# A change to a kernel

A Trainium2 kernel in Tile for eight cores. Each change is traced through the code before it is run; then its result is given, and at the end why.

## The inputs

From the reference program:

~~~python
kernel_name = 'mk_xattn_ffn_d2_seqx_r4_e722a4'
~~~

The reference program's inputs, by name, type and shape, before any split over the cores:

~~~text
x: bfloat16 [4, 512, 512]
ctx_1024: bfloat16 [4, 512, 256]
fside_BxSx2_0: bfloat16 [4, 512, 2]
L0_xattn_Wq: bfloat16 [128, 256]
L0_xattn_bq: bfloat16 [128]
L0_xattn_Wk: bfloat16 [128, 256]
L0_xattn_bk: bfloat16 [128]
L0_ffn_router_weight: bfloat16 [512]
L0_ffn_router_bias: bfloat16 [1]
L0_ffn_w1: bfloat16 [512, 2048]
L0_ffn_b1: bfloat16 [2048]
L0_ffn_w2: bfloat16 [2048, 512]
L0_ffn_b2: bfloat16 [512]
L1_xattn_Wq: bfloat16 [512, 512]
L1_xattn_Wkv: bfloat16 [256, 1024]
L1_xattn_Wout: bfloat16 [512, 512]
L1_xattn_bout: bfloat16 [512]
L1_ffn_weight: bfloat16 [512, 512]
L1_ffn_bias: bfloat16 [512]
~~~

## The kernel

This version passes the check below.

~~~python
import numpy as np
import concourse.bass as bass
from concourse import mybir
from concourse.libnrt import PhysicalAddress, get_dma_mask_from_physical, logical_to_physical_core_id
A = mybir.AluOpType
F = mybir.ActivationFunctionType
AX = mybir.AxisListType
BF = mybir.dt.bfloat16
F32 = mybir.dt.float32
EPS = 1e-5
MAGIC = 12582912.0
def input_shard_spec():
    return {
        "x": (("core_a", "core_b"), "hbm", None),
        "ctx_1024": (("core_a", "core_b"), None, None),
        "fside_BxSx2_0": (("core_a", "core_b"), None, None),
    }
def route_to_rank0(arm, rank):
    base = arm.logical - arm.logical % 8
    dst = logical_to_physical_core_id(base, arm.node_id_4, trn_type="TRN2")
    src = logical_to_physical_core_id(base + rank, arm.node_id_4, trn_type="TRN2")
    return PhysicalAddress.from_phys(dst, node_id=arm.node_id_4), get_dma_mask_from_physical(src, dst)
def kernel(tc, ins, outs):
    nc = tc.nc
    out = outs[0]
    x_in = ins["x"][0]
    ctx_in = ins["ctx_1024"][0]
    pos_in = ins["fside_BxSx2_0"][0]
    bf_np = mybir.dt.np(BF)
    ident_np = np.eye(128, dtype=np.float32).astype(bf_np)
    freqs = 10000.0 ** (-np.arange(4, dtype=np.float64) / 4.0) / (2.0 * np.pi)
    f8 = np.repeat(freqs, 2)
    sgn = np.tile(np.array([-1.0, 1.0]), 4)
    cst = np.zeros((128, 36), np.float32)
    cst[:, 0:16] = np.tile(f8 * sgn, 2)[None]
    cst[:, 16:32] = np.tile(f8, 2)[None]
    for i in range(4):
        cst[:, 32 + i] = (np.arange(128) // 16) % 4 == i
    ident_d = nc.inline_tensor(ident_np, name="ident_c")
    cst_d = nc.inline_tensor(cst, name="cst_c")
    pid = nc.vector.partition_id()
    ENG = mybir.EngineType
    with (
        tc.sbuf_pool(name="sb", bufs=1) as sb,
        tc.sbuf_pool(name="wk", bufs=2) as wk,
        tc.sbuf_pool(name="pt", bufs=3) as ptp,
        tc.psum_pool(name="lg", bufs=2) as lgp,
        tc.psum_pool(name="mm", bufs=3) as mmp,
        tc.psum_pool(name="avp", bufs=1) as avp,
    ):
        def mm_ps(dt=F32):
            return mmp.tile([128, 512] if dt == F32 else [128, 1024], dt, name="mm")
        def lg_ps():
            return lgp.tile([128, 1024], F32, name="lg")
        def vcopy(d, s):
            nc.vector.tensor_copy(d, s)
        def acopy(d, s):
            nc.scalar.copy(d, s)
        cstt = sb.tile([128, 36], F32, name="cstt")
        pos = sb.tile([128, 4, 2], BF, name="pos")
        ident = sb.tile([128, 128], BF, name="ident")
        ctx_sb = sb.tile([128, 4, 256], BF, name="ctx_sb")
        wqk = sb.tile([128, 2, 256], BF, name="wqk")
        bqk = sb.tile([128, 2], BF, name="bqk")
        x_sb = sb.tile([128, 2, 512], BF, name="x_sb")
        wkv = sb.tile([128, 2, 1024], BF, name="wkv")
        w1 = sb.tile([128, 4, 2048], BF, name="w1")
        b1r = sb.tile([16, 128], BF, name="b1r")
        bc = sb.tile([128, 4, 512], BF, name="bc")
        rb = sb.tile([128, 1], BF, name="rb")
        w2 = sb.tile([128, 16, 512], BF, name="w2")
        wq1 = sb.tile([128, 4, 512], BF, name="wq1")
        wl = sb.tile([128, 4, 512], BF, name="wl")
        wout = sb.tile([128, 4, 512], BF, name="wout")
        every = [sb.tile([128, 2, 8, 256], BF, name=f"every{t}") for t in range(2)]
        mine = [sb.tile([128, 512], BF, name=f"mine{t}") for t in range(2)]
        ov = out.rearrange("b (h t p) d -> p t (b h) d", h=2, t=2)
        with (tc.collective(replica_groups=[list(range(8))], shared_outs=[every[0][:], every[1][:]], sems=4) as cc,
              tc.manual_schedule(engines={ENG.PE, ENG.Activation, ENG.SP, ENG.DVE, ENG.Pool})):
            nc.sync.dma_start(out=ctx_sb[:], in_=ctx_in.rearrange("(k p) c -> p k c", p=128))
            nc.scalar.dma_start(out=ident[:], in_=ident_d[:, :])
            nc.scalar.dma_start(out=wqk[:, 1, :], in_=ins["L0_xattn_Wk"][:, :])
            nc.sync.dma_start(out=wqk[:, 0, :], in_=ins["L0_xattn_Wq"][:, :])
            nc.scalar.dma_start(out=pos[:], in_=pos_in.rearrange("(k p) c -> p k c", p=128))
            nc.scalar.dma_start(out=cstt[:], in_=cst_d[:, :])
            nc.scalar.preload_act_table(F.Exp)
            nc.gpsimd.dma_start(out=bqk[:, 1:2], in_=ins["L0_xattn_bk"][:].unsqueeze(1))
            nc.gpsimd.dma_start(out=bqk[:, 0:1], in_=ins["L0_xattn_bq"][:].unsqueeze(1))
            nc.sync.dma_start(out=wkv[:, :, 512:1024], in_=ins["L1_xattn_Wkv"].rearrange("(k p) c -> p k c", p=128)[:, :, 512:1024])
            nc.sync.dma_start(out=x_sb[:], in_=x_in.rearrange("(t p) d -> p t d", p=128))
            nc.sync.dma_start(out=wkv[:, :, 0:512], in_=ins["L1_xattn_Wkv"].rearrange("(k p) c -> p k c", p=128)[:, :, 0:512])
            nc.gpsimd.dma_start(out=b1r[:], in_=ins["L0_ffn_b1"].rearrange("(j p) -> j p", p=128))
            nc.gpsimd.dma_start(out=rb[:], in_=ins["L0_ffn_router_bias"][:].partition_broadcast(128))
            nc.gpsimd.dma_start(out=bc[:, 3, :], in_=ins["L0_ffn_router_weight"][:].partition_broadcast(128))
            for k in range(4):
                nc.sync.dma_start(out=w1[:, k, :], in_=ins["L0_ffn_w1"][k * 128:(k + 1) * 128, :])
            nc.sync.dma_start(out=bc[:, 0, :], in_=ins["L0_ffn_b2"][:].partition_broadcast(128))
            for k in range(4):
                nc.sync.dma_start(out=w2[:, 4 * k:4 * k + 4, :], in_=ins["L0_ffn_w2"][k * 512:(k + 1) * 512, :].rearrange("(k p) c -> p k c", p=128))
            nc.sync.dma_start(out=wq1[:], in_=ins["L1_xattn_Wq"].rearrange("(k p) c -> p k c", p=128))
            nc.sync.dma_start(out=bc[:, 1, :], in_=ins["L1_xattn_bout"][:].partition_broadcast(128))
            nc.sync.dma_start(out=wl[:], in_=ins["L1_ffn_weight"].rearrange("(k p) c -> p k c", p=128))
            nc.sync.dma_start(out=wout[:], in_=ins["L1_xattn_Wout"].rearrange("(k p) c -> p k c", p=128))
            nc.sync.dma_start(out=bc[:, 2, :], in_=ins["L1_ffn_bias"][:].partition_broadcast(128))
            neghalf = sb.tile([128, 1], F32, name="neghalf")
            nc.vector.memset(neghalf[:], -0.5)
            ones_f = sb.tile([128, 128], F32, name="ones_f")
            nc.vector.memset(ones_f[:], 1.0 / (512.0 * 512.0))
            vp = sb.tile([128, 4, 32, 18], BF, name="vp")
            nc.gpsimd.memset(vp[:, :, :, 16:18], 1.0)
            def transpose_to(ps, srcs, o=0):
                for i, s in enumerate(srcs):
                    nc.tensor.transpose(ps[:, o + i * 128:o + (i + 1) * 128], s, ident[:])
            def ln_st(pieces, tag):
                n = len(pieces)
                st = wk.tile([128, n, 6], F32, name="st_" + tag)
                for i, s in enumerate(pieces):
                    nc.vector.bn_stats(st[:, i, :], s)
                return st, tag
            def ln_ag(st, tag):
                mv = wk.tile([128, 2], F32, name="mv_" + tag)
                rs = wk.tile([128, 1], F32, name="rs_" + tag)
                nm = wk.tile([128, 1], F32, name="nm_" + tag)
                nc.vector.bn_aggr(mv[:], st[:])
                nc.vector.tensor_scalar_add(mv[:, 1:2], mv[:, 1:2], EPS)
                nc.gpsimd.tensor_tensor(rs[:], mv[:, 1:2], neghalf[:], op=A.pow)
                return mv, rs, nm
            def ln_s(pieces, tag):
                return ln_ag(*ln_st(pieces, tag))
            def ln_f(mv, rs, nm):
                nc.vector.tensor_scalar(nm[:], mv[:, 0:1], rs[:], -1.0, op0=A.mult, op1=A.mult)
                return rs, nm
            def ln_a(pieces, tag):
                return ln_f(*ln_s(pieces, tag))
            def ln_h(src, rs, nm, h, act=True):
                nc.vector.tensor_scalar(h[:, 0:256], src[:, 0:256], rs[:], nm[:], op0=A.mult, op1=A.add)
                if act:
                    nc.scalar.activation(h[:, 256:512], src[:, 256:512], F.Identity, bias=nm[:], scale=rs[:])
                else:
                    nc.vector.tensor_scalar(h[:, 256:512], src[:, 256:512], rs[:], nm[:], op0=A.mult, op1=A.add)
            def ln_t(h, hT, act=True):
                hTf = hT.rearrange("p a b -> p (a b)")
                if not act:
                    ps = mm_ps(BF)
                    transpose_to(ps, [h[:, i * 128:(i + 1) * 128] for i in range(4)])
                    vcopy(hTf, ps[:, 0:512])
                    return
                for o in range(2):
                    ps = mm_ps(BF)
                    transpose_to(ps, [h[:, (2 * o + i) * 128:(2 * o + i + 1) * 128] for i in range(2)])
                    (acopy if o else vcopy)(hTf[:, 256 * o:256 * o + 256], ps[:, 0:256])
            def ln_b(src, rs, nm, h, hT, act=True):
                ln_h(src, rs, nm, h, act)
                ln_t(h, hT, act)
            ctxT = sb.tile([128, 2, 512], BF, name="ctxT")
            wqkT = sb.tile([128, 4, 128], BF, name="wqkT")
            for j in range(2):
                ps = mm_ps(BF)
                transpose_to(ps, [ctx_sb[:, k, j * 128:(j + 1) * 128] for k in range(4)])
                (vcopy if j == 0 else acopy)(ctxT[:, j, :], ps[:, 0:512])
            wps = mm_ps(BF)
            transpose_to(wps, [wqk[:, 1, j * 128:(j + 1) * 128] for j in range(2)])
            vcopy(wqkT[:, 2:4, :].rearrange("p a b -> p (a b)"), wps[:, 0:256])
            posf = sb.tile([128, 4, 2], F32, name="posf")
            ang = sb.tile([128, 4, 2, 16], F32, name="ang")
            kk = sb.tile([128, 4, 2, 16], F32, name="kk")
            sc = sb.tile([128, 4, 2, 16], BF, name="sc")
            scq = sb.tile([128, 2, 2, 16], BF, name="scq")
            bqkf = sb.tile([128, 2], F32, name="bqkf")
            nc.vector.tensor_copy(bqkf[:], bqk[:])
            h0 = sb.tile([128, 2, 512], BF, name="h0")
            h0T = sb.tile([128, 2, 4, 128], BF, name="h0T")
            qkT = sb.tile([128, 2, 512], BF, name="qkT")
            for i in (1, 0):
                ps = mm_ps()
                for j in range(2):
                    nc.tensor.matmul(ps[:], lhsT=wqkT[:, 2 * i + j, :], rhs=ctxT[:, j, :], start=j == 0, stop=j == 1)
                if i == 1:
                    nc.vector.tensor_scalar(qkT[:, i, :], ps[:], bqkf[:, i:i + 1], None, op0=A.add)
                    wps = mm_ps(BF)
                    transpose_to(wps, [wqk[:, 0, j * 128:(j + 1) * 128] for j in range(2)])
                    acopy(wqkT[:, 0:2, :].rearrange("p a b -> p (a b)"), wps[:, 0:256])
                else:
                    nc.scalar.activation(qkT[:, i, :], ps[:], F.Identity, bias=bqkf[:, i:i + 1])
            kraw = sb.tile([128, 4, 512], BF, name="kraw")
            kro = sb.tile([128, 4, 512], BF, name="kro")
            ksw = sb.tile([128, 4, 512], BF, name="ksw")
            kr = sb.tile([128, 4, 512], BF, name="kr")
            def kv_mm(ps, k, v):
                for j in range(2):
                    nc.tensor.matmul(ps, lhsT=ctxT[:, j, k * 128:(k + 1) * 128], rhs=wkv[:, j, 512 * v:512 * v + 512], start=j == 0, stop=j == 1)
            def v_ev(ps, k, eng):
                (vcopy if eng else acopy)(vp[:, k, :, 0:16], ps.rearrange("p (h e) -> p h e", h=32))
            def k_ev(ps, k):
                nc.scalar.copy(kraw[:, k, :], ps)
            def rope(eng, dst, sw, src, cs):
                n = src.shape[1]
                eng[0].tensor_tensor(dst, src, cs[:, 0, :].unsqueeze(1).to_broadcast([128, n, 16]), op=A.mult)
                s4 = src.rearrange("p h (a b) -> p h a b", b=2)
                w4 = sw.rearrange("p h (a b) -> p h a b", b=2)
                c4 = cs[:, 1, :].rearrange("p (a b) -> p a b", b=2)
                for b in range(2):
                    eng[1].tensor_tensor(w4[:, :, :, b], s4[:, :, :, 1 - b], c4[:, :, b].unsqueeze(1).to_broadcast([128, n, 8]), op=A.mult)
            def k_rope(k):
                v = lambda a: a.rearrange("p (h e) -> p h e", h=32)
                rope((nc.vector, nc.gpsimd), v(kro[:, k, :]), v(ksw[:, k, :]), v(kraw[:, k, :]), sc[:, k])
                nc.vector.tensor_tensor(kro[:, k, :], kro[:, k, :], ksw[:, k, :], op=A.add)
            def k_T(k, eng):
                ps = mm_ps(BF)
                transpose_to(ps, [kro[:, k, c * 128:(c + 1) * 128] for c in range(4)])
                (vcopy if eng else acopy)(kr[:, :, k * 128:(k + 1) * 128], ps[:, 0:512].rearrange("p (c n) -> p c n", c=4))
            attT = sb.tile([128, 4, 512], BF, name="attT")
            en = [lg_ps() for _ in range(2)]
            eps_ = [en[m // 2][:, 512 * (m % 2):512 * (m % 2) + 512] for m in range(4)]
            v0 = mm_ps()
            kv_mm(v0[:], 0, 1)
            en.append(None)
            for m in range(4):
                nc.tensor.matmul(eps_[m], lhsT=qkT[:, 0, m * 128:(m + 1) * 128], rhs=qkT[:, 1, :], start=True, stop=True)
            ats = [sb.tile([128, 512], BF, name=f"at{m}") for m in range(4)]
            nms = [wk.tile([128, 1], F32, name=f"nm{m}") for m in range(4)]
            sms = [wk.tile([128, 1], F32, name=f"sm{m}") for m in range(4)]
            xps = [None, None]
            atp = [None] * 4
            def at_max(m):
                nc.vector.tensor_reduce(nms[m][:], eps_[m], axis=AX.X, op=A.max, negate=True)
            def at_exp(m):
                nc.scalar.activation(ats[m][:], eps_[m], F.Exp, bias=nms[m][:], accum_out=sms[m][:])
            def at_norm(m):
                nc.vector.reciprocal(sms[m][:], sms[m][:])
                nc.vector.tensor_scalar_mul(ats[m][:], ats[m][:], sms[m][:])
            def at_T(m):
                atp[m] = mm_ps(BF)
                transpose_to(atp[m], [ats[m][:, n * 128:(n + 1) * 128] for n in range(4)])
            def at_copy(m, eng):
                (vcopy if eng else acopy)(attT[:, :, m * 128:(m + 1) * 128], atp[m][:, 0:512].rearrange("p (a b) -> p a b", a=4))
            def h0_apply(t):
                nc.vector.tensor_scalar(h0[:, t, :], x_sb[:, t, :], l0[t][1][:], l0[t][2][:], op0=A.mult, op1=A.add)
            def h0_T(t):
                ps = mm_ps(BF)
                transpose_to(ps, [h0[:, t, i * 128:(i + 1) * 128] for i in range(4)])
                acopy(h0T[:, t].rearrange("p a b -> p (a b)"), ps[:, 0:512])
            def x1_id(t):
                xps[t] = avp.tile([128, 512], F32, name="av") if t == 0 else mm_ps()
                nc.tensor.matmul(xps[t][:], lhsT=ident[:], rhs=x_sb[:, t, :], start=True, stop=False, skip_group_check=True)
            def x1_mm(m, t):
                for n in range(4):
                    nc.tensor.matmul(xps[t][:, m * 128:(m + 1) * 128], lhsT=h0T[:, t, n, :], rhs=attT[:, n, m * 128:(m + 1) * 128],
                                     start=False, stop=n == 3, skip_group_check=True)
            b1c = sb.tile([128, 16], F32, name="b1c")
            l0 = [ln_s([x_sb[:, t, :]], "l0") for t in range(2)]
            nc.gpsimd.tensor_copy(posf[:], pos[:])
            for s in range(2):
                nc.gpsimd.tensor_tensor(
                    ang[:, :, s].rearrange("p c (a b) -> p c a b", a=2),
                    cstt[:, 16 - 16 * s:32 - 16 * s].rearrange("p (a b) -> p a b", a=2).unsqueeze(1).to_broadcast([128, 4, 2, 8]),
                    posf[:].unsqueeze(3).to_broadcast([128, 4, 2, 8]), op=A.mult)
            nc.gpsimd.tensor_scalar(ang[:, :, 0, :], ang[:, :, 0, :], 0.25, None, op0=A.add)
            nc.gpsimd.tensor_scalar(kk[:], ang[:], MAGIC, -MAGIC, op0=A.add, op1=A.add)
            nc.gpsimd.tensor_tensor(ang[:], ang[:], kk[:], op=A.subtract)
            at_max(0)
            ln_f(*l0[0])
            h0_apply(0)
            v_ev(v0[:], 0, 0)
            at_exp(0)
            at_max(1)
            h0_T(0)
            at_exp(1)
            bps = mm_ps(BF)
            nc.tensor.transpose(bps[:, 0:16], b1r[:], ident[0:16, 0:16])
            at_norm(0)
            at_max(2)
            at_norm(1)
            x1_id(0)
            at_T(0)
            at_exp(2)
            vps = lg_ps()
            for i in range(2):
                kv_mm(vps[:, 512 * i:512 * i + 512], 1 + i, 1)
            at_max(3)
            nc.vector.tensor_copy(b1c[:], bps[:, 0:16])
            at_copy(0, 0)
            at_T(1)
            at_copy(1, 1)
            ln_f(*l0[1])
            at_exp(3)
            v_ev(vps[:, 0:512], 1, 0)
            h0_apply(1)
            at_norm(2)
            x1_mm(0, 0)
            at_T(2)
            at_copy(2, 0)
            h0_T(1)
            x1_mm(1, 0)
            at_norm(3)
            at_T(3)
            at_copy(3, 1)
            v_ev(vps[:, 512:1024], 2, 0)
            x1_mm(2, 0)
            x1_id(1)
            x1_mm(0, 1)
            x1_mm(1, 1)
            x1_mm(3, 0)
            x1_mm(2, 1)
            x1_mm(3, 1)
            nc.scalar.activation(sc[:], ang[:], F.Sin, scale=2.0 * np.pi * 0.9999998)
            nc.scalar.preload_act_table(F.Gelu_apprx_tanh)
            h1 = sb.tile([128, 2, 512], BF, name="h1")
            h1T = sb.tile([128, 2, 4, 128], BF, name="h1T")
            s1 = sb.tile([128, 2, 512], F32, name="s1")
            sig = sb.tile([128, 2], F32, name="sig")
            st1 = [ln_st([xps[t][:, 0:256], xps[t][:, 256:512]], "l1") for t in range(1)]
            l1 = [ln_ag(*st1[0])]
            st1.append(ln_st([xps[1][:, 0:256], xps[1][:, 256:512]], "l1"))
            kps = lg_ps()
            for i in range(2):
                kv_mm(kps[:, 512 * i:512 * i + 512], i, 0)
            ln_f(*l1[0])
            ln_b(xps[0][:], l1[0][1], l1[0][2], h1[:, 0, :], h1T[:, 0])
            l1.append(ln_ag(*st1[1]))
            k_ev(kps[:, 0:512], 0)
            k_ev(kps[:, 512:1024], 1)
            nc.vector.tensor_copy(scq[:], sc[:, bass.ds((pid & 1) * 2, 2)])
            x2 = sb.tile([128, 2, 512], F32, name="x2")
            x2b = sb.tile([128, 2, 512], BF, name="x2b")
            h2 = sb.tile([128, 2, 512], BF, name="h2")
            h2T = sb.tile([128, 2, 4, 128], BF, name="h2T")
            gT = sb.tile([128, 2, 16, 128], BF, name="gT")
            def ffn1(t, q):
                ps = mm_ps() if q == 2 else lgp.tile([128, 512], F32, name="lg")
                for jj in range(4):
                    f = 4 * q + jj
                    for k in range(4):
                        nc.tensor.matmul(ps[:, jj * 128:jj * 128 + 128], lhsT=w1[:, k, f * 128:(f + 1) * 128], rhs=h1T[:, t, k, :],
                                         start=k == 0, stop=k == 3, skip_group_check=True)
                for jj in range(4):
                    f = 4 * q + jj
                    nc.scalar.activation(gT[:, t, f, :], ps[:, jj * 128:jj * 128 + 128], F.Gelu_apprx_tanh, bias=b1c[:, f:f + 1])
            hbs = [wk.tile([128, 1], F32, name=f"hb{t}") for t in range(2)]
            def router(t):
                sco = wk.tile([128, 1], F32, name="sco")
                junk = wk.tile([128, 512], BF, name="junk")
                nc.vector.scalar_tensor_tensor(junk[:], h1[:, t, :], 1.0, bc[:, 3, :], op0=A.mult, op1=A.mult, accum_out=sco[:])
                nc.vector.tensor_scalar(hbs[t][:], sco[:], rb[:], 0.5, op0=A.add, op1=A.mult)
                nc.scalar.activation(hbs[t][:], hbs[t][:], F.Tanh)
            def resid(t):
                nc.vector.tensor_tensor(s1[:, t, :], xps[t][:], h1[:, t, :], op=A.add)
                nc.vector.tensor_scalar(sig[:, t:t + 1], hbs[t][:], 0.5, 0.5, op0=A.mult, op1=A.add)
                nc.vector.scalar_tensor_tensor(s1[:, t, :], bc[:, 0, :], sig[:, t:t + 1], s1[:, t, :], op0=A.mult, op1=A.add)
            ps2 = {}
            def ffn2_mm(t, hh, f0, f1):
                if f0 == 0:
                    ps2[t, hh] = mm_ps()
                cs = slice(256 * hh, 256 * hh + 256)
                for f in range(f0, f1):
                    nc.tensor.matmul(ps2[t, hh][:, 0:256], lhsT=gT[:, t, f, :], rhs=w2[:, f, cs], start=f == 0, stop=f == 15)
            def ffn2_out(t, hh):
                cs = slice(256 * hh, 256 * hh + 256)
                nc.vector.scalar_tensor_tensor(x2[:, t, cs], ps2[t, hh][:, 0:256], sig[:, t:t + 1], s1[:, t, cs], op0=A.mult, op1=A.add)
            qm = sb.tile([128, 2, 4, 4, 128], BF, name="qm")
            qro = sb.tile([128, 2, 512], BF, name="qro")
            qsw = sb.tile([128, 2, 512], BF, name="qsw")
            absum = sb.tile([128, 4], F32, name="absum")
            abs1 = sb.tile([128, 1], F32, name="abs1")
            wsc = sb.tile([128, 3], F32, name="wsc")
            wg = sb.tile([128, 4, 512], BF, name="wg")
            wn = sb.tile([128, 4, 512], BF, name="wn")
            def tern_a(k):
                nc.vector.tensor_reduce(absum[:, k:k + 1], wl[:, k, :], axis=AX.X, op=A.add, apply_absolute_value=True)
            def tern_b():
                sc_ps = mm_ps()
                nc.vector.tensor_reduce(abs1[:], absum[:], axis=AX.X, op=A.add)
                nc.tensor.matmul(sc_ps[:, 0:1], lhsT=ones_f[:], rhs=abs1[:], start=True, stop=True)
                nc.vector.tensor_scalar(wsc[:, 0:1], sc_ps[:, 0:1], -1.0, None, op0=A.mult)
                nc.vector.tensor_scalar(wsc[:, 1:2], sc_ps[:, 0:1], 1e-10, 0.5, op0=A.add, op1=A.mult)
                nc.vector.tensor_scalar(wsc[:, 2:3], sc_ps[:, 0:1], 1e-10, -0.5, op0=A.add, op1=A.mult)
            def tern_c(k):
                nc.vector.tensor_scalar(wg[:, k, :], wl[:, k, :], wsc[:, 1:2], None, op0=A.is_gt)
                nc.vector.scalar_tensor_tensor(wn[:, k, :], wl[:, k, :], wsc[:, 2:3], wg[:, k, :], op0=A.is_lt, op1=A.subtract)
            attn = sb.tile([128, 2, 512], BF, name="attn")
            aT = sb.tile([128, 2, 4, 128], BF, name="aT")
            qps = {}
            qps = [None, None]
            def q_mm(t, c0, c1):
                if c0 == 0:
                    qps[t] = mm_ps()
                cs = slice(128 * c0, 128 * c1)
                for k in range(4):
                    nc.tensor.matmul(qps[t][:, cs], lhsT=h2T[:, t, k, :], rhs=wq1[:, k, cs], start=k == 0, stop=k == 3, skip_group_check=True)
            def q_rope(t, c0, c1):
                v = lambda a: a[:, 128 * c0:128 * c1].rearrange("p (h e) -> p h e", e=16)
                rope((nc.vector, nc.vector), v(qro[:, t, :]), v(qsw[:, t, :]), v(qps[t][:]), scq[:, t])
                cs = slice(128 * c0, 128 * c1)
                nc.vector.tensor_tensor(qro[:, t, cs], qro[:, t, cs], qsw[:, t, cs], op=A.add)
            def q_T(t, c, both=False):
                ps = mm_ps(BF)
                transpose_to(ps, [qro[:, t, c * 128:(c + 1) * 128]])
                for i in range(4):
                    m = cstt[:, 32 + i:33 + i]
                    if both and i % 2:
                        nc.scalar.mul(qm[:, t, c, i, :], ps[:, 0:128], m)
                    else:
                        nc.vector.tensor_scalar_mul(qm[:, t, c, i, :], ps[:, 0:128], m)
            router(0)
            ffn1(0, 0)
            ln_f(*l1[1])
            ln_h(xps[1][:], l1[1][1], l1[1][2], h1[:, 1, :])
            ffn1(0, 1)
            ln_t(h1[:, 1, :], h1T[:, 1])
            k_rope(0)
            router(1)
            resid(0)
            ffn1(0, 2)
            resid(1)
            ffn1(0, 3)
            k_rope(1)
            def k_new(k):
                ps = mm_ps()
                kv_mm(ps[:], k, 0)
                k_ev(ps[:], k)
            k_new(2)
            tern_a(0)
            ffn2_mm(0, 0, 0, 16)
            ffn2_out(0, 0)
            k_new(3)
            k_rope(2)
            ffn2_mm(0, 1, 0, 16)
            tern_a(1)
            ffn2_out(0, 1)
            l2 = ln_s([x2[:, 0, 0:256], x2[:, 0, 256:512]], "l2")
            ps = mm_ps()
            kv_mm(ps[:], 3, 1)
            v_ev(ps[:], 3, 0)
            k_T(0, 1)
            ffn1(1, 0)
            ln_f(*l2)
            ln_h(x2[:, 0, :], l2[1], l2[2], h2[:, 0, :])
            k_rope(3)
            k_T(1, 1)
            ffn1(1, 1)
            ln_t(h2[:, 0, :], h2T[:, 0])
            tern_a(2)
            tern_a(3)
            ffn1(1, 2)
            q_mm(0, 0, 1)
            k_T(2, 1)
            q_rope(0, 0, 1)
            ffn1(1, 3)
            q_T(0, 0)
            nc.scalar.preload_act_table(F.Exp)
            nc.gpsimd.tensor_tensor(x2b[:, 0, :], x2[:, 0, :], bc[:, 1, :], op=A.add)
            k_T(3, 1)
            q_mm(0, 1, 4)
            q_rope(0, 1, 4)
            units = [(t, c, kc) for t in range(2) for c in range(4) for kc in range(4)]
            lgs = {}
            avs = {}
            pTs = {}
            def logits(u):
                t, c, kc = units[u]
                lg = lg_ps()
                for g in range(2):
                    nc.tensor.matmul(lg[:, 512 * g:512 * g + 512], lhsT=kr[64 * g:64 * g + 64, c, kc * 128:(kc + 1) * 128],
                                     rhs=qm[64 * g:64 * g + 64, t, c, :, :].rearrange("p i n -> p (i n)"), start=True, stop=True)
                lgs[u] = lg
            def expo(u):
                pT = ptp.tile([128, 8, 128], BF, name="pT")
                nc.scalar.activation(pT[:].rearrange("p a b -> p (a b)"), lgs[u][:], F.Exp, scale=0.25)
                pTs[u] = pT
            def av_mm(u):
                t, c, kc = units[u]
                if kc == 0:
                    avs[t, c] = avp.tile([128, 8, 64], F32, name="av")
                av = avs[t, c]
                for hl in range(8):
                    nc.tensor.matmul(av[:, hl, 0:17], lhsT=pTs[u][:, hl, :], rhs=vp[:, kc, 8 * c + hl, 0:17],
                                     start=kc == 0 and hl == 0, stop=kc == 3, skip_group_check=True)
                if kc == 3:
                    rden = wk.tile([128, 8], F32, name="rden")
                    nc.vector.reciprocal(rden[:], av[:, :, 16])
                    nc.vector.tensor_tensor(attn[:, t, c * 128:(c + 1) * 128].rearrange("p (h e) -> p h e", h=8), av[:, :, 0:16],
                                            rden[:].unsqueeze(2).to_broadcast([128, 8, 16]), op=A.mult)
            def a_T(t, cs):
                ps = mm_ps(BF)
                transpose_to(ps, [attn[:, t, c * 128:(c + 1) * 128] for c in cs])
                vcopy(aT[:, t, cs[0]:cs[-1] + 1, :].rearrange("p a b -> p (a b)"), ps[:, 0:128 * len(cs)])
            wT = sb.tile([128, 4, 512], BF, name="wT")
            def tern_d(i):
                ps = mm_ps(BF)
                transpose_to(ps, [wn[:, o, i * 128:(i + 1) * 128] for o in range(4)])
                vcopy(wT[:, i, :], ps[:, 0:512])
            x3b = sb.tile([128, 2, 512], F32, name="x3b")
            h3 = sb.tile([128, 2, 512], BF, name="h3")
            h3T = sb.tile([128, 2, 4, 128], BF, name="h3T")
            ops = {}
            def out_mm(t, cs):
                if t not in ops:
                    ops[t] = mm_ps()
                    nc.tensor.matmul(ops[t][:], lhsT=ident[:], rhs=x2b[:, t, :], start=True, stop=False)
                for c in cs:
                    nc.tensor.matmul(ops[t][:], lhsT=aT[:, t, c, :], rhs=wout[:, c, :], start=False, stop=c == 3)
            l3 = {}
            def tail_ln(t):
                l3[t] = ln_s([ops[t][:]], "l3")
            def tail_h(t, act):
                ln_f(*l3[t])
                ln_h(ops[t][:], l3[t][1], l3[t][2], h3[:, t, :], act)
            def tail_T(t, act):
                ln_t(h3[:, t, :], h3T[:, t], act)
            def x3_bias(t):
                nc.vector.tensor_tensor(x3b[:, t, :], ops[t][:], bc[:, 2, :], op=A.add)
            fps = {}
            def fin_mm(t, hh):
                fps[t, hh] = mm_ps()
                cs = slice(256 * hh, 256 * hh + 256)
                for i in range(4):
                    nc.tensor.matmul(fps[t, hh][:, 0:256], lhsT=h3T[:, t, i, :], rhs=wT[:, i, cs], start=i == 0, stop=i == 3)
                nc.vector.scalar_tensor_tensor(mine[t][:, cs], fps[t, hh][:, 0:256], wsc[:, 0:1], x3b[:, t, cs], op0=A.mult, op1=A.add)
            def gather(t):
                for arm in tc.SwitchCoreId([mybir.EngineType.Pool, mybir.EngineType.SP]):
                    rank = arm.logical % 8
                    dst, mask = route_to_rank0(arm, rank)
                    for hh in range(2):
                        cs = slice(256 * hh, 256 * hh + 256)
                        sem = cc.sems[2 * t + hh]
                        if rank:
                            cc.remote_dma(every[t][:, hh, rank, :], mine[t][:, cs], remote_sem=sem,
                                          pid=dst.pnc, routing_id=dst.rid, dma_engine_mask=mask)
                        else:
                            if hh == 0:
                                cc.wait_entry_barrier(synchronizes=[every[t][:]])
                            total = sum(bin(route_to_rank0(arm, r)[1]).count("1") for r in range(1, 8))
                            nc.sync.dma_start(out=ov[:, t, 0, cs], in_=mine[t][:, cs])
                            cc.wait_inc(sem, total, acquire=[every[t][:, hh]])
                            nc.sync.dma_start(out=ov[:, t, 1:8, cs], in_=every[t][:, hh, 1:8, :])
            L = lambda f, *a: (lambda: f(*a))
            l2b = {}
            def ln2_a():
                l2b[1] = ln_s([x2[:, 1, 0:256], x2[:, 1, 256:512]], "l2")
            def ln2_c():
                ln_t(h2[:, 1, :], h2T[:, 1], False)
            def ln2_b():
                ln_f(*l2b[1])
                ln_h(x2[:, 1, :], l2b[1][1], l2b[1][2], h2[:, 1, :], False)
                nc.gpsimd.tensor_tensor(x2b[:, 1, :], x2[:, 1, :], bc[:, 1, :], op=A.add)
            def tern_h(i, a):
                if a == 0:
                    tps[i] = mm_ps(BF)
                transpose_to(tps[i], [wn[:, o, i * 128:(i + 1) * 128] for o in (2 * a, 2 * a + 1)], 256 * a)
                if a == 1:
                    vcopy(wT[:, i, :], tps[i][:, 0:512])
            tps = {}
            fill = {
                0: [L(q_T, 0, 1), L(ffn2_mm, 1, 0, 8, 12)],
                1: [L(ffn2_mm, 1, 0, 12, 16), L(ffn2_out, 1, 0)],
                2: [L(ffn2_mm, 1, 1, 0, 5)],
                3: [L(ffn2_mm, 1, 1, 5, 10), L(q_T, 0, 2)],
                4: [L(ffn2_mm, 1, 1, 10, 16), L(ffn2_out, 1, 1), L(ln2_a)],
                5: [L(tern_b)],
                6: [L(ln2_b)],
                7: [L(q_T, 0, 3)],
                8: [L(ln2_c)],
                9: [L(a_T, 0, [0])],
                10: [L(q_mm, 1, 0, 1), L(q_mm, 1, 1, 2), L(q_rope, 1, 0, 1)],
                11: [L(q_mm, 1, 2, 4), L(q_rope, 1, 1, 4)],
                12: [L(q_T, 1, 0)],
                13: [L(q_T, 1, 1)],
                14: [L(a_T, 0, [1, 2])],
                15: [L(tern_c, 0)],
                16: [L(q_T, 1, 2)],
                17: [L(a_T, 0, [3]), L(tern_c, 1)],
                18: [L(out_mm, 0, [0])],
                19: [L(out_mm, 0, [1, 2]), L(tern_c, 2)],
                20: [L(out_mm, 0, [3]), L(tail_ln, 0), L(tern_c, 3)],
                21: [L(tern_h, 0, 0), L(tern_h, 0, 1)],
                22: [L(tail_h, 0, False), L(q_T, 1, 3)],
                23: [L(tern_h, 1, 0), L(tern_h, 1, 1)],
                24: [L(tern_h, 2, 0), L(tern_h, 2, 1)],
                25: [L(tail_T, 0, False), L(x3_bias, 0)],
                26: [L(tern_h, 3, 0), L(tern_h, 3, 1)],
                27: [L(fin_mm, 0, 0)],
                28: [L(fin_mm, 0, 1), L(gather, 0)],
                29: [L(a_T, 1, [0, 1, 2])],
                30: [L(out_mm, 1, [0, 1])],
                31: [L(out_mm, 1, [2])],
            }
            n = len(units)
            logits(0)
            ffn2_mm(1, 0, 0, 4)
            logits(1)
            ffn2_mm(1, 0, 4, 8)
            for u in range(n):
                expo(u)
                if u + 2 < n:
                    logits(u + 2)
                av_mm(u)
                for f in fill.get(u, []):
                    f()
            a_T(1, [3])
            out_mm(1, [3])
            tail_ln(1)
            tail_h(1, True)
            tail_T(1, True)
            x3_bias(1)
            fin_mm(1, 0)
            fin_mm(1, 1)
            gather(1)
~~~

## The check

Each version is built for the chip and then run in the instruction-level simulator with its race detector on. The run must end, and the outputs must be finite and agree with the reference within bounds. A version can fail by a data race, a semaphore race, a deadlock, NaN or inf, wrong values, a read of memory that it has not written, or a refusal by the build. The simulator fills memory that was never written with NaN and refuses most reads of bytes that still belong to an earlier tile. Tile gives a tile its slot at its first write; tiles of one tag take their slots in the order in which the code first writes them, while other ready work may be reordered; a deadlock over slots is found when the kernel is built.

## Change 1, to the kernel above

~~~diff
--- before.py
+++ after.py
@@ -9,6 +9,7 @@
 F32 = mybir.dt.float32
 EPS = 1e-5
 MAGIC = 12582912.0
+GUARD = 0.97 * (60.0 * 4.0) ** 2
 def input_shard_spec():
     return {
         "x": (("core_a", "core_b"), "hbm", None),
@@ -201,6 +202,11 @@
                 c4 = cs[:, 1, :].rearrange("p (a b) -> p a b", b=2)
                 for b in range(2):
                     eng[1].tensor_tensor(w4[:, :, :, b], s4[:, :, :, 1 - b], c4[:, :, b].unsqueeze(1).to_broadcast([128, n, 8]), op=A.mult)
+            gmax = {}
+            def guard_k(k):
+                gmax[k] = guard_n2(n2k[:, k:k + 1], kraw[:, k, :])
+            def guard_q(t):
+                gmax[4 + t] = guard_n2(n2[:, 1:2], qro[:, t, :])
             def k_rope(k):
                 v = lambda a: a.rearrange("p (h e) -> p h e", h=32)
                 rope((nc.vector, nc.gpsimd), v(kro[:, k, :]), v(ksw[:, k, :]), v(kraw[:, k, :]), sc[:, k])
@@ -209,6 +215,20 @@
                 ps = mm_ps(BF)
                 transpose_to(ps, [kro[:, k, c * 128:(c + 1) * 128] for c in range(4)])
                 (vcopy if eng else acopy)(kr[:, :, k * 128:(k + 1) * 128], ps[:, 0:512].rearrange("p (c n) -> p c n", c=4))
+            n2k = sb.tile([128, 4], F32, name="n2k")
+            n2 = sb.tile([128, 2], F32, name="n2")
+            n2b = sb.tile([128, 2], BF, name="n2b")
+            g1 = sb.tile([1, 2], F32, name="g1")
+            safe = [sb.tile([1, 1], mybir.dt.int32, name=f"safe{t}") for t in range(2)]
+            def guard_n2(dst, src):
+                sq = wk.tile([128, 32, 16], F32, name="sq")
+                hn = wk.tile([128, 32, 1], F32, name=f"hn{len(gmax)}")
+                nc.gpsimd.tensor_tensor(sq[:].rearrange("p h e -> p (h e)"), src, src, op=A.mult)
+                n = 8
+                while n:
+                    nc.gpsimd.tensor_tensor(sq[:, :, 0:n] if n > 1 else hn[:], sq[:, :, 0:n], sq[:, :, n:2 * n], op=A.add)
+                    n //= 2
+                return lambda: nc.vector.tensor_reduce(dst, hn[:, :, 0], axis=AX.X, op=A.max)
             attT = sb.tile([128, 4, 512], BF, name="attT")
             en = [lg_ps() for _ in range(2)]
             eps_ = [en[m // 2][:, 512 * (m % 2):512 * (m % 2) + 512] for m in range(4)]
@@ -368,14 +388,16 @@
             def tern_a(k):
                 nc.vector.tensor_reduce(absum[:, k:k + 1], wl[:, k, :], axis=AX.X, op=A.add, apply_absolute_value=True)
             def tern_b():
+                nc.vector.tensor_reduce(abs1[:], absum[:], axis=AX.X, op=A.add)
+            def tern_s():
                 sc_ps = mm_ps()
-                nc.vector.tensor_reduce(abs1[:], absum[:], axis=AX.X, op=A.add)
                 nc.tensor.matmul(sc_ps[:, 0:1], lhsT=ones_f[:], rhs=abs1[:], start=True, stop=True)
                 nc.vector.tensor_scalar(wsc[:, 0:1], sc_ps[:, 0:1], -1.0, None, op0=A.mult)
                 nc.vector.tensor_scalar(wsc[:, 1:2], sc_ps[:, 0:1], 1e-10, 0.5, op0=A.add, op1=A.mult)
                 nc.vector.tensor_scalar(wsc[:, 2:3], sc_ps[:, 0:1], 1e-10, -0.5, op0=A.add, op1=A.mult)
+            def tern_g(k):
+                nc.gpsimd.tensor_scalar(wg[:, k, :], wl[:, k, :], wsc[:, 1:2], None, op0=A.is_gt)
             def tern_c(k):
-                nc.vector.tensor_scalar(wg[:, k, :], wl[:, k, :], wsc[:, 1:2], None, op0=A.is_gt)
                 nc.vector.scalar_tensor_tensor(wn[:, k, :], wl[:, k, :], wsc[:, 2:3], wg[:, k, :], op0=A.is_lt, op1=A.subtract)
             attn = sb.tile([128, 2, 512], BF, name="attn")
             aT = sb.tile([128, 2, 4, 128], BF, name="aT")
@@ -392,15 +414,17 @@
                 rope((nc.vector, nc.vector), v(qro[:, t, :]), v(qsw[:, t, :]), v(qps[t][:]), scq[:, t])
                 cs = slice(128 * c0, 128 * c1)
                 nc.vector.tensor_tensor(qro[:, t, cs], qro[:, t, cs], qsw[:, t, cs], op=A.add)
-            def q_T(t, c, both=False):
+            def q_T(t, c):
                 ps = mm_ps(BF)
                 transpose_to(ps, [qro[:, t, c * 128:(c + 1) * 128]])
-                for i in range(4):
-                    m = cstt[:, 32 + i:33 + i]
-                    if both and i % 2:
-                        nc.scalar.mul(qm[:, t, c, i, :], ps[:, 0:128], m)
-                    else:
-                        nc.vector.tensor_scalar_mul(qm[:, t, c, i, :], ps[:, 0:128], m)
+                if t == 0 and c == 0:
+                    for i in range(4):
+                        nc.vector.tensor_scalar_mul(qm[:, t, c, i, :], ps[:, 0:128], cstt[:, 32 + i:33 + i])
+                else:
+                    qT = wk.tile([128, 128], BF, name="qT")
+                    vcopy(qT[:], ps[:, 0:128])
+                    nc.gpsimd.tensor_tensor(qm[:, t, c], qT[:].unsqueeze(1).to_broadcast([128, 4, 128]),
+                                            cstt[:, 32:36].unsqueeze(2).to_broadcast([128, 4, 128]), op=A.mult)
             router(0)
             ffn1(0, 0)
             ln_f(*l1[1])
@@ -414,6 +438,7 @@
             resid(1)
             ffn1(0, 3)
             k_rope(1)
+            guard_k(0)
             def k_new(k):
                 ps = mm_ps()
                 kv_mm(ps[:], k, 0)
@@ -424,6 +449,7 @@
             ffn2_out(0, 0)
             k_new(3)
             k_rope(2)
+            guard_k(1)
             ffn2_mm(0, 1, 0, 16)
             tern_a(1)
             ffn2_out(0, 1)
@@ -436,6 +462,8 @@
             ln_f(*l2)
             ln_h(x2[:, 0, :], l2[1], l2[2], h2[:, 0, :])
             k_rope(3)
+            guard_k(2)
+            guard_k(3)
             k_T(1, 1)
             ffn1(1, 1)
             ln_t(h2[:, 0, :], h2T[:, 0])
@@ -489,16 +517,73 @@
                 ps = mm_ps(BF)
                 transpose_to(ps, [wn[:, o, i * 128:(i + 1) * 128] for o in range(4)])
                 vcopy(wT[:, i, :], ps[:, 0:512])
+            def guard_f(t):
+                if t == 0:
+                    nc.vector.tensor_reduce(n2[:, 0:1], n2k[:], axis=AX.X, op=A.max)
+                gmax[4 + t]()
+                vcopy(n2b[:], n2[:])
+            def guard_g(t):
+                ps = mm_ps(BF)
+                for i in range(2):
+                    nc.tensor.transpose(ps[0:1, i * 128:(i + 1) * 128], n2b[:, i:i + 1], ident[:])
+                nc.vector.tensor_reduce(g1[:], ps[0:1, 0:256].rearrange("p (a n) -> p a n", a=2), axis=AX.X, op=A.max)
+                nc.vector.tensor_tensor(g1[:, 0:1], g1[:, 0:1], g1[:, 1:2], op=A.mult)
+                nc.vector.tensor_scalar(safe[t][:], g1[:, 0:1], GUARD, None, op0=A.is_le)
+            oks = {}
+            def guard_l(t):
+                oks[t] = nc.values_load(safe[t][0:1, 0:1], min_val=0, max_val=1,
+                                        skip_runtime_bounds_check_because="it is the result of a comparison, 0 or 1")
+            def fallback(t):
+                lg, tp = mm_ps(), mm_ps(BF)
+                with tc.If(oks[t] < 1):
+                    with tc.For_i(0, 4) as c:
+                        kc = wk.tile([128, 1, 512], BF, name="fkc")
+                        qc = wk.tile([128, 1, 4, 128], BF, name="fqc")
+                        vc = wk.tile([128, 4, 1, 8, 18], BF, name="fvc")
+                        vcopy(kc[:], kr[:, bass.ds(c, 1), :])
+                        vcopy(qc[:], qm[:, t, bass.ds(c, 1), :, :])
+                        vcopy(vc[:, :, 0], vp[:, :, bass.ds(c * 8, 8), :])
+                        ac = wk.tile([128, 1, 2, 4, 16], BF, name="fac")
+                        with tc.For_i(0, 4) as i:
+                            qi = wk.tile([128, 1, 128], BF, name="fqi")
+                            vi = wk.tile([128, 4, 2, 1, 18], BF, name="fvi")
+                            ai = wk.tile([128, 2, 1, 16], BF, name="fai")
+                            vcopy(qi[:], qc[:, 0, bass.ds(i, 1), :])
+                            for g in range(2):
+                                vcopy(vi[:, :, g], vc[:, :, 0, bass.ds(i + 4 * g, 1), :])
+                                nc.tensor.matmul(lg[:], lhsT=qi[64 * g:64 * g + 64, 0, :], rhs=kc[64 * g:64 * g + 64, 0, :], start=True, stop=True)
+                                nm = wk.tile([128, 1], F32, name="fnm")
+                                p = wk.tile([128, 512], BF, name="fp")
+                                pT = wk.tile([128, 4, 128], BF, name="fpT")
+                                nc.vector.tensor_reduce(nm[:], lg[:], axis=AX.X, op=A.max)
+                                nc.vector.tensor_scalar(nm[:], nm[:], -0.25, None, op0=A.mult)
+                                nc.scalar.activation(p[:], lg[:], F.Exp, bias=nm[:], scale=0.25)
+                                transpose_to(tp, [p[:, k * 128:(k + 1) * 128] for k in range(4)])
+                                vcopy(pT[:].rearrange("p a b -> p (a b)"), tp[:, 0:512])
+                                for k in range(4):
+                                    nc.tensor.matmul(lg[:, 0:17], lhsT=pT[:, k, :], rhs=vi[:, k, g, 0, 0:17], start=k == 0, stop=k == 3)
+                                rd = wk.tile([128, 1], F32, name="frd")
+                                nc.vector.reciprocal(rd[:], lg[:, 16:17])
+                                nc.vector.tensor_scalar_mul(ai[:, g, 0, :], lg[:, 0:16], rd[:])
+                            vcopy(ac[:, 0, :, bass.ds(i, 1), :], ai[:])
+                        vcopy(attn[:, t, bass.ds(c * 128, 128)], ac[:].rearrange("p o g i e -> p (o g i e)"))
+                    transpose_to(tp, [attn[:, t, c * 128:(c + 1) * 128] for c in range(4)])
+                    vcopy(aT[:, t].rearrange("p a b -> p (a b)"), tp[:, 0:512])
+                    out_start(t)
             x3b = sb.tile([128, 2, 512], F32, name="x3b")
             h3 = sb.tile([128, 2, 512], BF, name="h3")
             h3T = sb.tile([128, 2, 4, 128], BF, name="h3T")
             ops = {}
+            def out_start(t):
+                nc.tensor.matmul(ops[t][:], lhsT=ident[:], rhs=x2b[:, t, :], start=True, stop=False, skip_group_check=True)
+                for c in range(3):
+                    nc.tensor.matmul(ops[t][:], lhsT=aT[:, t, c, :], rhs=wout[:, c, :], start=False, stop=False, skip_group_check=True)
             def out_mm(t, cs):
                 if t not in ops:
                     ops[t] = mm_ps()
-                    nc.tensor.matmul(ops[t][:], lhsT=ident[:], rhs=x2b[:, t, :], start=True, stop=False)
+                    nc.tensor.matmul(ops[t][:], lhsT=ident[:], rhs=x2b[:, t, :], start=True, stop=False, skip_group_check=True)
                 for c in cs:
-                    nc.tensor.matmul(ops[t][:], lhsT=aT[:, t, c, :], rhs=wout[:, c, :], start=False, stop=c == 3)
+                    nc.tensor.matmul(ops[t][:], lhsT=aT[:, t, c, :], rhs=wout[:, c, :], start=False, stop=c == 3, skip_group_check=True)
             l3 = {}
             def tail_ln(t):
                 l3[t] = ln_s([ops[t][:]], "l3")
@@ -533,6 +618,9 @@
                             nc.sync.dma_start(out=ov[:, t, 0, cs], in_=mine[t][:, cs])
                             cc.wait_inc(sem, total, acquire=[every[t][:, hh]])
                             nc.sync.dma_start(out=ov[:, t, 1:8, cs], in_=every[t][:, hh, 1:8, :])
+            def guard_kmax():
+                for k in range(4):
+                    gmax[k]()
             L = lambda f, *a: (lambda: f(*a))
             l2b = {}
             def ln2_a():
@@ -551,35 +639,35 @@
                     vcopy(wT[:, i, :], tps[i][:, 0:512])
             tps = {}
             fill = {
-                0: [L(q_T, 0, 1), L(ffn2_mm, 1, 0, 8, 12)],
-                1: [L(ffn2_mm, 1, 0, 12, 16), L(ffn2_out, 1, 0)],
-                2: [L(ffn2_mm, 1, 1, 0, 5)],
+                0: [L(q_T, 0, 1), L(ffn2_mm, 1, 0, 8, 12), L(tern_b)],
+                1: [L(ffn2_mm, 1, 0, 12, 16), L(ffn2_out, 1, 0), L(guard_q, 0)],
+                2: [L(ffn2_mm, 1, 1, 0, 5), L(tern_s)],
                 3: [L(ffn2_mm, 1, 1, 5, 10), L(q_T, 0, 2)],
                 4: [L(ffn2_mm, 1, 1, 10, 16), L(ffn2_out, 1, 1), L(ln2_a)],
-                5: [L(tern_b)],
-                6: [L(ln2_b)],
-                7: [L(q_T, 0, 3)],
+                5: [L(q_T, 0, 3)],
+                6: [L(ln2_b), L(tern_g, 0)],
+                7: [L(guard_kmax)],
                 8: [L(ln2_c)],
-                9: [L(a_T, 0, [0])],
+                9: [L(a_T, 0, [0]), L(guard_f, 0)],
                 10: [L(q_mm, 1, 0, 1), L(q_mm, 1, 1, 2), L(q_rope, 1, 0, 1)],
-                11: [L(q_mm, 1, 2, 4), L(q_rope, 1, 1, 4)],
-                12: [L(q_T, 1, 0)],
-                13: [L(q_T, 1, 1)],
-                14: [L(a_T, 0, [1, 2])],
-                15: [L(tern_c, 0)],
-                16: [L(q_T, 1, 2)],
-                17: [L(a_T, 0, [3]), L(tern_c, 1)],
-                18: [L(out_mm, 0, [0])],
-                19: [L(out_mm, 0, [1, 2]), L(tern_c, 2)],
-                20: [L(out_mm, 0, [3]), L(tail_ln, 0), L(tern_c, 3)],
+                11: [L(q_mm, 1, 2, 4), L(guard_g, 0)],
+                12: [L(q_rope, 1, 1, 4)],
+                13: [L(q_T, 1, 0), L(tern_g, 1), L(tern_c, 0)],
+                14: [L(a_T, 0, [1, 2]), L(q_T, 1, 1), L(guard_q, 1)],
+                15: [L(q_T, 1, 2)],
+                16: [L(q_T, 1, 3), L(tern_c, 1)],
+                17: [L(a_T, 0, [3]), L(tern_g, 2)],
+                18: [L(out_mm, 0, [0]), L(guard_l, 0)],
+                19: [L(out_mm, 0, [1, 2]), L(tern_g, 3), L(tern_c, 2)],
+                20: [L(fallback, 0), L(out_mm, 0, [3]), L(tail_ln, 0)],
                 21: [L(tern_h, 0, 0), L(tern_h, 0, 1)],
-                22: [L(tail_h, 0, False), L(q_T, 1, 3)],
-                23: [L(tern_h, 1, 0), L(tern_h, 1, 1)],
-                24: [L(tern_h, 2, 0), L(tern_h, 2, 1)],
+                22: [L(tail_h, 0, False), L(guard_f, 1)],
+                23: [L(tern_h, 1, 0), L(tern_h, 1, 1), L(tern_c, 3)],
+                24: [L(tern_h, 2, 0), L(tern_h, 2, 1), L(guard_g, 1)],
                 25: [L(tail_T, 0, False), L(x3_bias, 0)],
                 26: [L(tern_h, 3, 0), L(tern_h, 3, 1)],
                 27: [L(fin_mm, 0, 0)],
-                28: [L(fin_mm, 0, 1), L(gather, 0)],
+                28: [L(fin_mm, 0, 1), L(gather, 0), L(guard_l, 1)],
                 29: [L(a_T, 1, [0, 1, 2])],
                 30: [L(out_mm, 1, [0, 1])],
                 31: [L(out_mm, 1, [2])],
@@ -597,6 +685,7 @@
                 for f in fill.get(u, []):
                     f()
             a_T(1, [3])
+            fallback(1)
             out_mm(1, [3])
             tail_ln(1)
             tail_h(1, True)
~~~

### Trace

1. Hunks in order.
- `GUARD` constant.
- `guard_k`, `guard_q`, and `guard_n2` with tags `sq`, `hn0`..`hn5`; tiles `n2k`, `n2`, `n2b`, `g1`, `safe0/1`.
- `tern_b` is split into `tern_b` and `tern_s`; the `wg` compare moves from `tern_c` to `tern_g` on GpSimd.
- `q_T`, except for t=0, c=0: copy to `qT`, then one GpSimd product into `qm`.
- Four `guard_k` calls.
- `guard_f`, `guard_g`, `guard_l`, and `fallback` with two `mm` tiles and eleven `f*` tags.
- `out_start`; `skip_group_check` in `out_mm`.
- `guard_kmax`; the `fill` table is rearranged; `fallback(1)` near the end.

2. SBUF space, bytes per partition, small tiles rounded to 32. The first `sb` group through `mine` is 77568. Through `vp` it is 82720, through `qkT` 93408, through `kr` 109792, through `ats` 117984, through `gT` 144704, through `wn` 165280, through `h3T` 181664. The `pt` pool adds 6144 and the old `wk` tags 2 × 1984 = 3968, giving 191776. New `sb` tiles add 192. New `wk` tags are 2048 + 768 + 256 + 1024 + 1024 + 1152 + 256 + 256 + 288 + 64 + 32 + 1024 + 1024 + 32 = 9248, twice is 18496. The total is 210464. The Trainium skill's SBUF page gives about 208 KiB usable, 212992 bytes. About 2.5 KB remain.

3. `guard_n2`. The square fills `sq[128,32,16]`; n runs 8, 4, 2, 1, and the last trip writes `hn`, so every part read was written. Are the names unique? `len(gmax)` is 0, 1, 2, 3 for the keys, 4 and 5 for the queries, because each call is stored before the next. Each GpSimd step reads its own partitions only, and Tile supplies the waits. `kraw[:, 3, :]` is written by `k_new(3)` before `guard_k(3)`. `qro[:, 0]` is finished by `q_rope(0, 1, 4)` before the loop; `qro[:, 1]` at u=12, before `guard_q(1)` at 14.

4. Guard values. `guard_kmax` at 7 fills all four columns of `n2k`; `guard_f(0)` at 9 reduces them into `n2[:, 0:1]` and calls `gmax[4]()` for column 1, so both columns precede `vcopy(n2b[:], n2[:])`. For t=1 column 0 stays. `guard_g` transposes a [128,1] slice to `ps[0:1, ...]`, and reads 256 written columns. `safe[t]` is written at 11 and 24, loaded at 18 and 28, used at 20 and after the loop. The order is sound.

5. `q_T` against its readers. Unit u+2 is issued in trip u before its fill. `q_T(0,1)` at 0 precedes logits(4) at 2; `q_T(0,2)` at 3 precedes logits(8) at 6; `q_T(0,3)` at 5 precedes logits(12) at 10. `q_T(1,0)` at 13 precedes logits(16) at 14; the rest, at 14, 15 and 16, precede trips 18, 22 and 26. The GpSimd operands `qT`, `cstt`, `qm` are all in SBUF, so no PSUM rule is touched.

6. Slots of `mm`, three. At u=2..4 `ps2[1,1]` is held, `sc_ps` and the `q_T(0,2)` tile are short. At u=10..12 `qps[1]` is held, with `guard_g` beside it. At u=20 `ops[0]` is held, and `lg` and `tp` take the other two. After the loop `ops[1]`, `lg`, `tp` again make three. Could a fixed rotation hand `ops[0]`'s bank to a later tile too soon? Allocation is from a free pool, and two slots return after the branch. This count closes.

7. `fallback` arithmetic. Head order is 4g+i: `vc` is indexed `i + 4 * g`, and `ac` is [128,1,2,4,16] flattened over g, i, e, which matches the normal layout. `out_start` restarts `ops[t]` with identity and c=0..2; c=3 follows outside the branch in `out_mm(…, [3])`. Either path leaves the same sum.

8. Ternary chain: who writes `wg` and `wn` before each reader? `tern_b` at 0 follows all four `tern_a`. `tern_s` at 2 writes `wsc`. The calls then run:
- `tern_g(0)` at 6, `tern_c(0)` at 13
- `tern_g(1)` at 13, `tern_c(1)` at 16
- `tern_g(2)` at 17, `tern_c(2)` at 19
- `tern_g(3)` at 19, `tern_c(3)` at 23

Each `wg` part precedes its `tern_c`.

9. Now the readers of `wn`. `tern_h(i, a)` has `[wn[:, o, i * 128:(i + 1) * 128] for o in (2 * a, 2 * a + 1)]`. With a=1, o is 2 and 3. The table keeps `21: [L(tern_h, 0, 0), L(tern_h, 0, 1)]`, so trip 21 reads `wn[:, 3, 0:128]`. The old trip 20 ended with `L(tern_c, 3)`; the new one is `[L(fallback, 0), L(out_mm, 0, [3]), L(tail_ln, 0)]`. The only writer is now the last entry of `23: [L(tern_h, 1, 0), L(tern_h, 1, 1), L(tern_c, 3)]`.

10. Does anything else write `wn[:, 3, :]`? `wn` is a single `sb` tile of one buffer, and only `tern_c` writes it. So trip 21 reads columns 0:128 of part 3 before any write, and trip 23 reads 128:256 the same way, ahead of `tern_c(3)` in its own list. Could a dependency delay the transposes until `tern_c(3)`? Dependencies are formed from accesses already traced; a write coded later makes a write-after-read edge, putting `tern_c(3)` after the reads. PE is also under `manual_schedule`. Only `tern_h(2, 1)` and `tern_h(3, 1)` see the written part.

11. Consequence. The first faulty instruction is the transpose with o=3 in `tern_h(0, 1)`. It reads bytes never written, filled with NaN; unless the run stops first, the copy would carry them into `wT[:, 0, 384:512]`, and `fin_mm(0, 1)` would use them for columns 256:512 of the output.

12. Weighing. Space, slots, guard order and fallback layout close. The unwritten read of `wn[:, 3]` occurs on every schedule, whether or not the branch is taken. The forecast is a read of never-written memory at trip 21; NaN in the output would be its later symptom.

Verdict before the run: it reads memory that it has not written, or goes out of bounds (chance of passing: 3 in 100).

### Result

The version produced NaN or inf.

~~~text
concourse.bass_interp.WorkerFailure: Worker process crashed during simulation: 1 (exit code 1), 2 (exit code 1), 3 (exit code 1), 4 (exit code 1), 5 (exit code 1), 6 (exit code 1), 7 (exit code 1), 8 (exit code 1)
Worker 1 raised bass_rust.NonfiniteError: mm_1380 has 16384 nan elements, 25%
(The other workers' errors are in this exception's `raised`, and on stderr.)
~~~

## Trying a fix

Step 9 holds, with step 10 and the instruction that step 11 names. All eight workers stop; the printed message is worker 1's. In `mm_1380`, 16384 is one 128 × 128 block, 25% of the 65536 elements that `vcopy(wT[:, i, :], tps[i][:, 0:512])` reads: the o=3 block. A repair must code `tern_c(3)` after `tern_g(3)` and before trip 21.

~~~diff
--- before.py
+++ after.py
@@ -660,8 +660,8 @@
                 18: [L(out_mm, 0, [0]), L(guard_l, 0)],
                 19: [L(out_mm, 0, [1, 2]), L(tern_g, 3), L(tern_c, 2)],
-                20: [L(fallback, 0), L(out_mm, 0, [3]), L(tail_ln, 0)],
+                20: [L(fallback, 0), L(out_mm, 0, [3]), L(tail_ln, 0), L(tern_c, 3)],
                 21: [L(tern_h, 0, 0), L(tern_h, 0, 1)],
                 22: [L(tail_h, 0, False), L(guard_f, 1)],
-                23: [L(tern_h, 1, 0), L(tern_h, 1, 1), L(tern_c, 3)],
+                23: [L(tern_h, 1, 0), L(tern_h, 1, 1)],
                 24: [L(tern_h, 2, 0), L(tern_h, 2, 1), L(guard_g, 1)],
                 25: [L(tail_T, 0, False), L(x3_bias, 0)],
~~~

Trip 20 now writes `wn[:, 3, :]` after `tern_g(3)` in trip 19 and before every `tern_h`; parts 0 to 2 are already written at trips 13, 16 and 19. No tile or slot is added, and Tile supplies the wait from GpSimd to VectorE. The build already passed with both fallbacks. What remains is a fault that the early stop hid, in the second guard, `fallback(1)` or the final gather; the counts in the trace make that unlikely. Chance of passing: 90 in 100.

The patched version passed the check.

The run confirms that coding `tern_c(3)` in trip 20 removes the NaN and that no second fault stops the check; the patched version was not run on a chip. The patch cures the fault and keeps the rest of the change. It gives up only the later place of `tern_c(3)` in the VectorE order. Moving `tern_h(0, 1)` and `tern_h(1, 1)` behind it would be another place to mend, so a place before trip 21 is not the only repair, as the text before the run had it; that other repair was not run.

## Why change 1 failed

The deciding rule is in the code's order: a part of a tile must be written earlier in code order than its reader, because a write coded later gives no wait to an earlier read. Before the change, `L(tern_c, 3)` at the end of trip 20 came before all four readers, `tern_h(0, 1)` to `tern_h(3, 1)`; the change left the first two ahead of it.

On a chip this does harm too: the transposes would take leftover SBUF bytes as ternary weights, `wT` would hold them, and `fin_mm` would compute wrong outputs.

The trace in hindsight. The forecast named the right fault but not the reported outcome: its verdict was a read of unwritten memory, and the check reported NaN or inf. Steps 9 and 10 decide the case, and they hold. Step 11 names the right instruction but makes the reach too wide: `fin_mm(0, 1)` computes columns 256:512, and `wT[:, 0, 384:512]` enters only columns 384:512 of them. Step 12 expected NaN in the output as a later symptom; the run stopped earlier, at a PSUM tile. Step 6 rests on the free-pool account of slots, and the pass of the patched version shows that the build accepts them. Whether that run took the fallback branch is not shown.

To carry over. When a schedule table is reordered, list for each moved writer every reader of its tile with the indices expanded: here `tern_h(i, 1)` reads part 3 for every i, so `tern_c(3)` must come before the first of them.
